# A change to a kernel

A Trainium2 kernel in raw Bass. Each change is traced through the code before it is run; then its result is given, and at the end why.

## The inputs

From the reference program:

~~~python
kernel_name = 'mk_gps_d1_gnn_r8_894e48'
~~~

The reference program's inputs, by name, type and shape:

~~~text
x: float32 [12500, 256]
src: int32 [212500]
dst: int32 [212500]
L0_gnn_W_gcn: float32 [256, 256]
L0_gnn_b_gcn: float32 [256]
L0_gnn_W_V: float32 [256, 256]
L0_mix_w_qkv: float32 [1536, 256]
L0_mix_w_out: float32 [256, 512]
L0_mix_b_out: float32 [256]
L0_ffn_sW1: float32 [256, 256]
L0_ffn_sb1: float32 [256]
L0_ffn_sW2: float32 [256, 128]
L0_ffn_sb2: float32 [128]
L0_ffn_sW3: float32 [128, 256]
L0_ffn_sb3: float32 [256]
L0_ffn_eW1: float32 [4, 256, 128]
L0_ffn_eb1: float32 [4, 128]
L0_ffn_eW2: float32 [4, 128, 64]
L0_ffn_eb2: float32 [4, 64]
L0_ffn_eW3: float32 [4, 64, 256]
L0_ffn_eb3: float32 [4, 256]
L0_ffn_gW: float32 [256, 4]
L0_ffn_gb: float32 [4]
~~~

## The kernel

This version passes the check below. Parts that the changes do not touch are left out, as marked.

~~~python
import math
from contextlib import ExitStack
import concourse.bass as bass
import numpy as np
from concourse import mybir
from concourse.bass import ds
F32, BF16, I32 = mybir.dt.float32, mybir.dt.bfloat16, mybir.dt.int32
ALU = mybir.AluOpType
ACT = mybir.ActivationFunctionType
AX = mybir.AxisListType.X
N, E = 12500, 212500
P = 128
NT = -(-N // P)
NPAD = NT * P
LAST = N - (NT - 1) * P
D = 256
K = 7
GE = K * P
NG = E // GE
TAILT = -(-(E - NG * GE) // P)
ET = NG * K + TAILT
W = 64
ZN = NPAD + W
HEADS, DH = 8, 64
INNER = HEADS * DH
NP = NT // 2
CH = 7
NCH = NT // CH
GP1 = NT
GPP = 3
NPL = (NG - GP1) // GPP
EPS_LN = 1e-5
EPS_NRM = 1e-12
BETA = 0.1
R9 = 3 * 3 * 5
LB = 8
WH = -(-W // LB) + 1
DA = -(-NPAD // (LB * P))
BG = 3
NB = NG // BG
NCA = 12
T_ACT = 3
NWEIGHTS = 18
# ... lines 44 to 47 left out
def build(nc, x, src_t, dst_t, dst_rows, w_kvT, w_q, w_oT, w_V, w_gcn, b_gcn, b_out, sW1, eW1, sW2, eW2,
          sW3, eW3, gW, gb, h_bias, o_bias, c_ident, c_iota, c_rank, c_limit, c_pick, c_parts, c_low, c_trash, out):
    table = nc.dram_tensor("table", (NPAD, 3 * D), BF16, kind="Internal").ap()
    zsum = nc.dram_tensor("zsum", (NPAD + P, D), F32, kind="Internal").ap()
    ctx = ExitStack()
    with ctx:
        def sb(name, shape, dt=F32):
            return ctx.enter_context(nc.sbuf_tensor(name, shape, dt))
        def sem(name):
            return ctx.enter_context(nc.semaphore(name))
        zT = sb("zT", [P, 2, ZN])
        G = sb("G", [P, 2 * K, 3 * D], BF16)
# ... lines 60 to 162 left out
        pb = [ctx.enter_context(nc.psum_tensor(f"bank{i}", [P, 512], F32)) for i in range(8)]
        AGG = [pb[s][:, 0:2 * W].rearrange("p (c w) -> p c w", c=2) for s in range(2)]
        S = {n: sem("s_" + n) for n in (
# ... lines 166 to 169 left out
            "kn xk0 xk1 xkpad td tr tt k_ps v_ps sq vs chain_kv ks dots hth mid_w mid_p mid_d "
            "rs stand_v stand_p stand_s xf0 xf1 xf2 xf3 xfpad tf ttr ttf ag p12 vv ssq rr y st nb u tru ut gates lg eg gap ed w5 wt wtc "
            "h1 h1e wb h2 h2e h2w pout oo st0 st1 "
            "g_idx g_gat g_e g_ch g_sum g_copy g_sc g_zero g_clear g_ztr g_zld g_zcp g_oh g_ab g_dps").split()}
        def stand(e):
            e.sem_inc(S[{"Pool": "stand_p", "SP": "stand_s"}.get(e.engine.name, "stand_v")], 1)
# ... lines 176 to 191 left out
        def dve_onehot(dve, g, s, k=K):
            wait(dve, S["agg"], g - 1)
            nc.vector.tensor_tensor(oh[:, s, 0:k, :],
                                    dloc[:, ds(g * K, k)].unsqueeze(2).to_broadcast([P, k, W]),
                                    iota_w[:, :].unsqueeze(1).to_broadcast([P, k, W]),
                                    ALU.is_equal).then_inc(S["oh"], 1)
        def pe_group(pe, g, it, s, k=K):
            pe.wait_ge(S[f"gat{s}"], it * (16 * K) + 16 * k)
            pe.wait_ge(S["oh"], g + 1)
            wait(pe, S["acc"], g - 1)
            for j in range(k):
                for part in range(3):
                    for c in range(2):
                        o_ = part * D + c * P
                        last = nc.tensor.matmul(AGG[s][:, c, :], G[:, s * K + j, o_:o_ + P], oh[:, s, j, :],
                                                start=(j == 0 and part == 0 and c == 0),
                                                stop=(j == k - 1 and part == 2 and c == 1),
                                                skip_group_check=True)
            last.then_inc(S["agg"], 1)
        def dve_group_add(dve, g, s):
            dve.wait_ge(S["agg"], g + 1)
            wait(dve, S["acc"], g)
            b, = first_columns(base_i[0:1, ds(g, 1)], mybir.EngineType.DVE, NPAD)
            win = zT[:, :, ds(b, W)]
            nc.vector.tensor_tensor(win, win, AGG[s], ALU.add).then_inc(S["acc"], 1)
        def dve_polish(dve, v, guess, tmp, to, sem_, at_):
            V = nc.vector
# ... lines 219 to 224 left out
        KPS = (2, 7)
# ... lines 226 to 368 left out
        def act_a_scale(act, j, it, s):
            wait(act, S["ttr"], 2 * j)
            for t in range(2):
                act.wait_ge(S[f"xf{2 * s + t}"], it * 16 + 16)
                nc.scalar.activation(tf[:, t, :], xf[:, 2 * s + t, :], ACT.Identity,
                                     scale=c_[:, ds(2 * j + t, 1)],
                                     bias=cb[:, ds(2 * j + t, 1)]).then_inc(S["tf"], 1)
        def pe_a_transpose(pe, j):
            for t in range(2):
                pe.wait_ge(S["tf"], 2 * j + t + 1)
                wait(pe, S["vv"], 4 * j)
                for c in range(2):
                    last = nc.tensor.transpose(pb[2][:, t * 256 + c * P:t * 256 + c * P + P],
                                               tf[:, t, c * P:c * P + P], ident[:, :])
                last.then_inc(S["ttr"], 1)
        def act_a_transposed(act, j):
            wait(act, S["p12"], 2 * j)
            for t in range(2):
                act.wait_ge(S["ttr"], 2 * j + 2)
                nc.scalar.activation(ttf[:, t, :], pb[2][:, t * 256:t * 256 + 256],
                                     ACT.Copy).then_inc(S["ttf"], 1)
        def dve_a_sum(dve, j, groups):
            wait(dve, S["p12"], 2 * j)
            if groups is not None:
                wait(dve, S["acc"], groups)
            for t in range(2):
                dve.wait_ge(S["ttf"], 2 * j + t + 1)
                nc.vector.tensor_tensor(ag[:, t, :].rearrange("p (c n) -> p c n", c=2),
                                        ttf[:, t, :].rearrange("p (c n) -> p c n", c=2),
                                        zT[:, :, ds((2 * j + t) * P, P)], ALU.add).then_inc(S["ag"], 1)
        def pe_a(pe, j, t):
            pe.wait_ge(S["ag"], 2 * j + t + 1)
            pe.wait_ge(S["ttf"], 2 * j + 2)
            wait(pe, S["y"], 6 * j - 4)
            for c in range(2):
                nc.tensor.matmul(pb[2][:, t * D:t * D + D], ag[:, t, c * P:c * P + P], wg[:, c, :],
                                 start=(c == 0), stop=(c == 1))
            for c in range(2):
                last = nc.tensor.matmul(pb[3 + t][:, :], ttf[:, t, c * P:c * P + P], mp[:, c, :],
                                        start=(c == 0), stop=(c == 1))
            last.then_inc(S["p12"], 1)
        def dve_a_v(dve, j):
            for t in range(2):
                n = 2 * j + t
                dve.wait_ge(S["p12"], 2 * j + 2)
                wait(dve, S["rr"], 2 * j)
                nc.vector.scalar_tensor_tensor(vv[:, t, :], bB[:, :], dsq[:, ds(n, 1)], pb[2][:, t * D:t * D + D],
                                               ALU.mult, ALU.add).then_inc(S["vv"], 1)
                dve.wait_ge(S["vv"], 2 * n + 1)
                nc.vector.scalar_tensor_tensor(vv[:, t, :], pb[3 + t][:, 0:D], deg[:, ds(n, 1)], vv[:, t, :],
                                               ALU.mult, ALU.add).then_inc(S["vv"], 1)
        def act_a_relu(act, j):
            wait(act, S["y"], 6 * j)
            for t in range(2):
                n = 2 * j + t
                act.wait_ge(S["vv"], 2 * n + 2)
                nc.scalar.activation(rr[:, t, :], vv[:, t, :], ACT.Relu).then_inc(S["rr"], 1)
                act.wait_ge(S["rr"], n + 1)
                wait(act, S["ssq"], n)
                nc.scalar.activation(sqf, rr[:, t, :], ACT.Square,
                                     accum_out=ss[:, t:t + 1]).then_inc(S["ssq"], 1)
        NCOLS = 24
        NST = 12
        def dve_a_y1(dve, j, s):
            V, st, y = nc.vector, S["st"], S["y"]
            dve.wait_ge(S["ssq"], 2 * j + 2)
            V.tensor_tensor(lo, ss, tiny2[:, ds(j * 2, 2)], ALU.max).then_inc(st, 1)
            wait(dve, S["oo"], 2 * j - 2)
            for t in range(2):
                V.scalar_tensor_tensor(yy[:, s, t, :], pb[3 + t][:, D:2 * D], q[:, ds(2 * j + t, 1)],
                                       xf[:, 2 * s + t, :], ALU.mult, ALU.add).then_inc(y, 1)
            for t in range(2):
                dve.wait_ge(y, 6 * j + 1 + t)
                V.tensor_tensor(yy[:, s, t, :], yy[:, s, t, :], boB[:, :], ALU.add).then_inc(y, 1)
        def dve_a_y2(dve, j, s):
            V, st, y, b0 = nc.vector, S["st"], S["y"], NST * j
            dve.wait_ge(S["rs"], 4 * j + 2)
            dve_polish(dve, lo, rs0, nt_, inv, st, b0 + 1)
            dve.wait_ge(y, 6 * j + 4)
            for t in range(2):
                V.scalar_tensor_tensor(yy[:, s, t, :], rr[:, t, :], inv[:, t:t + 1], yy[:, s, t, :],
                                       ALU.mult, ALU.add).then_inc(y, 1)
            for t in range(2):
                dve.wait_ge(y, 6 * j + 5 + t)
                V.bn_stats(bnf[:, t, :], yy[:, s, t, :]).then_inc(st, 1)
            dve.wait_ge(st, b0 + 6)
            stand(dve)
            for t in range(2):
                V.bn_aggr(mvf[:, t, :], bnf[:, t, :]).then_inc(st, 1)
            dve.wait_ge(st, b0 + 8)
            V.tensor_scalar(vr, mvf[:, :, 1], EPS_LN, None, ALU.add).then_inc(st, 1)
        def dve_a_y3(dve, j):
            dve.wait_ge(S["rs"], 4 * j + 4)
            wait(dve, S["u"], 2 * j)
            dve_polish(dve, vr, rs1, nt_, rstd, S["st"], NST * j + 9)
            nc.vector.scalar_tensor_tensor(nb_, mvf[:, :, 0], -1.0, rstd, ALU.mult, ALU.mult).then_inc(S["nb"], 1)
        def act_a_norm1(act, j):
            act.wait_ge(S["st"], NST * j + 1)
            nc.scalar.activation(rs0, lo, ACT.Ln, scale=2.0 ** 20).then_inc(S["rs"], 1)
            act.wait_ge(S["rs"], 4 * j + 1)
            nc.scalar.activation(rs0, rs0, ACT.Exp, scale=-0.5, bias=lnb[:, :]).then_inc(S["rs"], 1)
        def act_a_norm2(act, j):
            act.wait_ge(S["st"], NST * j + 9)
            nc.scalar.activation(rs1, vr, ACT.Ln).then_inc(S["rs"], 1)
            act.wait_ge(S["rs"], 4 * j + 3)
            nc.scalar.activation(rs1, rs1, ACT.Exp, scale=-0.5).then_inc(S["rs"], 1)
        def act_a_u(act, j, s):
            wait(act, S["tru"], j)
            act.wait_ge(S["nb"], j + 1)
            for t in range(2):
                nc.scalar.activation(uu[:, t, :], yy[:, s, t, :], ACT.Identity, scale=rstd[:, t:t + 1],
                                     bias=nb_[:, t:t + 1]).then_inc(S["u"], 1)
        def pe_b_transpose(pe, j):
            pe.wait_ge(S["u"], 2 * j + 2)
            wait(pe, S["h2w"], 2 * j)
            for t in range(2):
                for c in range(2):
                    last = nc.tensor.transpose(pb[5][:, c * 256 + t * P:c * 256 + t * P + P],
                                               uu[:, t, c * P:c * P + P], ident[:, :])
            last.then_inc(S["tru"], 1)
        def act_b_transposed(act, j):
            act.wait_ge(S["tru"], j + 1)
            wait(act, S["h1"], 6 * j)
            nc.scalar.activation(uT, pb[5][:, :].rearrange("p (c n) -> p c n", c=2),
                                 ACT.Copy).then_inc(S["ut"], 1)
        H1PS = [pb[b][:, h * 256:h * 256 + 256] for b in (6, 7, 6) for h in range(2)]
        H2PS = [pb[7][:, 0:256], pb[7][:, 256:512], pb[6][:, 0:256]]
        WBPS = [pb[5][:, 0:256], pb[5][:, 256:512]]
        OPS = [pb[7][:, 0:256], pb[7][:, 256:512]]
        GPS = pb[5][:, 0:8].rearrange("p (t e) -> p t e", t=2)
        WTPS = pb[5][0:R9, 0:256]
        def pe_b_gates(pe, j):
            pe.wait_ge(S["ut"], j + 1)
            for t in range(2):
                for c in range(2):
                    last = nc.tensor.matmul(GPS[:, t, :], uT[:, c, t * P:t * P + P], gw[:, c, :],
                                            start=(c == 0), stop=(c == 1))
            last.then_inc(S["gates"], 1)
        def pe_b_first(pe, j, ms):
            for m in ms:
                if m == 0:
                    wait(pe, S["oo"], 2 * j)
                if m == 4:
                    pe.wait_ge(S["h1e"], 6 * j + 2)
                for c in range(2):
                    last = nc.tensor.matmul(H1PS[m], w1[:, c, m, :], uT[:, c, :],
                                            start=(c == 0), stop=(c == 1))
                last.then_inc(S["h1"], 1)
        def act_b_first(act, j, ms):
            for m in ms:
                act.wait_ge(S["h1"], 6 * j + m // 2 * 2 + 2)
                if m == 0:
                    wait(act, S["h2"], 3 * j)
                nc.scalar.activation(h1[:, m, :], H1PS[m], ACT.Relu, bias=hb[:, m:m + 1]).then_inc(S["h1e"], 1)
        NGATE = 21
        def dve_b_gate1(dve, j):
            ga = S["gap"]
            dve.wait_ge(S["gates"], j + 1)
            nc.vector.tensor_tensor(lg, GPS, gbB[:, :].rearrange("p (t e) -> p t e", t=2),
                                    ALU.add).then_inc(ga, 1)
            dve.wait_ge(ga, NGATE * j + 1)
            nc.vector.tensor_reduce(v2[0], lg, AX, ALU.max).then_inc(ga, 1)
            dve.wait_ge(ga, NGATE * j + 2)
            nc.vector.tensor_tensor(lg, lg, v2[0].unsqueeze(2).to_broadcast([P, 2, 4]),
                                    ALU.subtract).then_inc(ga, 1)
        def act_b_gate1(act, j):
            act.wait_ge(S["gap"], NGATE * j + 3)
            nc.scalar.activation(e_g, lg, ACT.Exp).then_inc(S["eg"], 1)
        def dve_b_gate2(dve, j):
            ga = S["gap"]
            n = [3]
            def chain(ins):
                ins.then_inc(ga, 1)
                n[0] += 1
                dve.wait_ge(ga, NGATE * j + n[0])
            V = nc.vector
            rk = rank[:, :].rearrange("p (t e) -> p t e", t=2)
            def bc(v):
                return v.unsqueeze(2).to_broadcast([P, 2, 4])
            dve.wait_ge(S["eg"], j + 1)
            chain(V.tensor_reduce(v2[1], e_g, AX, ALU.add))
            chain(V.reciprocal(v2[2], v2[1]))
            chain(V.tensor_tensor(gt, e_g, bc(v2[2]), ALU.mult))
            chain(V.tensor_reduce(v2[3], gt, AX, ALU.max))
            chain(V.tensor_tensor(t8, gt, bc(v2[3]), ALU.is_equal))
            chain(V.tensor_tensor(t8, t8, rk, ALU.mult))
            chain(V.tensor_reduce(v2[4], t8, AX, ALU.max))
            chain(V.tensor_tensor(o1, rk, bc(v2[4]), ALU.is_equal))
            chain(V.scalar_tensor_tensor(g2, o1, -4.0, gt, ALU.mult, ALU.add))
            chain(V.tensor_reduce(v2[5], g2, AX, ALU.max))
            V.tensor_tensor(v2[7], v2[5], v2[3], ALU.subtract).then_inc(S["lg"], 1)
            chain(V.tensor_tensor(t8, g2, bc(v2[5]), ALU.is_equal))
            chain(V.tensor_tensor(t8, t8, rk, ALU.mult))
            chain(V.tensor_reduce(v2[6], t8, AX, ALU.max))
            chain(V.tensor_tensor(o2, rk, bc(v2[6]), ALU.is_equal))
            assert n[0] == NGATE - 4
        def act_b_gate2(act, j):
            act.wait_ge(S["lg"], j + 1)
            nc.scalar.activation(v2[8], v2[7], ACT.Exp).then_inc(S["ed"], 1)
        def dve_b_gate3(dve, j):
            ga = S["gap"]
            V = nc.vector
            def bc(v):
                return v.unsqueeze(2).to_broadcast([P, 2, 4])
            dve.wait_ge(S["ed"], j + 1)
            V.tensor_scalar(v2[11], v2[8], 1.0, None, ALU.add).then_inc(ga, 1)
            dve.wait_ge(ga, NGATE * j + NGATE - 3)
            V.reciprocal(v2[9], v2[11]).then_inc(ga, 1)
            dve.wait_ge(ga, NGATE * j + NGATE - 2)
            V.tensor_tensor(o1, o1, bc(v2[9]), ALU.mult).then_inc(ga, 1)
            V.tensor_tensor(v2[10], v2[8], v2[9], ALU.mult).then_inc(ga, 1)
            dve.wait_ge(ga, NGATE * j + NGATE)
            V.tensor_tensor(o2, o2, bc(v2[10]), ALU.mult).then_inc(S["w5"], 1)
            dve.wait_ge(S["w5"], 6 * j + 1)
            V.tensor_tensor(w5[:, :, 0:4], o1, o2, ALU.add).then_inc(S["w5"], 1)
            dve.wait_ge(S["w5"], 6 * j + 2)
            wait(dve, S["wt"], j)
            def thrice(v):
                return v.unsqueeze(2).to_broadcast([P, 2, 3, 5])
            V.tensor_copy(w9[:, :, 0], thrice(w5)).then_inc(S["w5"], 1)
            dve.wait_ge(S["w5"], 6 * j + 3)
            V.tensor_tensor(w5r, w5, w9[:, :, 0, 0], ALU.subtract).then_inc(S["w5"], 1)
            dve.wait_ge(S["w5"], 6 * j + 4)
            V.tensor_copy(w9[:, :, 1], thrice(w5r)).then_inc(S["w5"], 1)
            dve.wait_ge(S["w5"], 6 * j + 5)
            V.tensor_tensor(w9[:, :, 2], thrice(w5r), w9[:, :, 1], ALU.subtract).then_inc(S["w5"], 1)
        def pe_b_weights(pe, j):
            pe.wait_ge(S["w5"], 6 * j + 6)
            for t in range(2):
                last = nc.tensor.matmul(WTPS[:, t * P:t * P + P], w9[:, t].rearrange("p i j e -> p (i j e)"),
                                        ident_b[:, :], start=True, stop=True)
            last.then_inc(S["wt"], 1)
        def dve_b_weights(dve, j):
            dve.wait_ge(S["wt"], j + 1)
            wait(dve, S["pout"], 2 * j)
            nc.vector.tensor_copy(wT[0:R9, :], WTPS).then_inc(S["wtc"], 1)
        def pe_b_second(pe, j):
            pe.wait_ge(S["wtc"], j + 1)
            pe.wait_ge(S["h1e"], 6 * j + 6)
            for r in range(2):
                last = nc.tensor.matmul(WBPS[r], pick_b[:, r, :], wT[0:R9, :], start=True, stop=True)
            last.then_inc(S["wb"], 1)
            for c in range(2):
                last = nc.tensor.matmul(H2PS[0], w2s[:, c, :], h1[:, c, :], start=(c == 0), stop=(c == 1))
            last.then_inc(S["h2"], 1)
            for r in range(2):
                for e in range(2):
                    last = nc.tensor.matmul(H2PS[1 + r][e * 64:e * 64 + 64, :], w2e[:, 2 * r + e, :],
                                            h1[:, 2 + 2 * r + e, :], start=True, stop=True)
                last.then_inc(S["h2"], 1)
        def act_b_second(act, j):
            wait(act, S["pout"], 2 * j)
            for m in range(3):
                act.wait_ge(S["h2"], 3 * j + max(m, 1) + 1)
                nc.scalar.activation(h2[:, m, :], H2PS[m], ACT.Relu, bias=hb[:, 6 + m:7 + m]).then_inc(S["h2e"], 1)
        def dve_b_second(dve, j):
            dve.wait_ge(S["wb"], j + 1)
            for r in range(2):
                dve.wait_ge(S["h2e"], 3 * j + 2 + r)
                nc.vector.tensor_tensor(h2[:, 1 + r, :], h2[:, 1 + r, :], WBPS[r], ALU.mult).then_inc(S["h2w"], 1)
        def pe_b_out(pe, j):
            pe.wait_ge(S["h2e"], 3 * j + 3)
            pe.wait_ge(S["h2w"], 2 * j + 2)
            for t in range(2):
                o_ = t * P
                nc.tensor.matmul(OPS[t], h2[:, 0, o_:o_ + P], w3[:, 0, :], start=True, stop=False)
                nc.tensor.matmul(OPS[t], wT[0:R9, o_:o_ + P], ob9[:, :], start=False, stop=False)
                for r in range(2):
                    last = nc.tensor.matmul(OPS[t], h2[:, 1 + r, o_:o_ + P], w3[:, 1 + r, :],
                                            start=False, stop=(r == 1))
                last.then_inc(S["pout"], 1)
        def dve_b_out(dve, j, it, s):
            wait(dve, S[f"st{s}"], it * 32)
            for t in range(2):
                dve.wait_ge(S["pout"], 2 * j + 2)
                nc.vector.tensor_tensor(oo[:, s, t, :], yy[:, s, t, :], OPS[t], ALU.add).then_inc(S["oo"], 1)
        def sp_b_out(sp, j, s, last=False):
            for t in range(2):
                sp.wait_ge(S["oo"], 2 * j + t + 1)
                stand(sp)
                rows = LAST if last and t == 1 else P
                sp.dma_start(out[ds((2 * j + t) * P, rows), :], oo[0:rows, s, t, :]).then_inc(S[f"st{s}"], 16)
        g_row_i = arena[:, 5400:5528].bitcast(I32)
        g_row, g_cmp = arena[:, 5528:5656], arena[:, 5656:5784]
# ... lines 653 to 660 left out
        GD = 11
        g_oha = G[:, 0:4, :].rearrange("p k f -> p (k f)")[:, 0:GD * P].rearrange("p (k n) -> p k n", k=GD)
        g_ohb = G[:, 4:8, :].rearrange("p k f -> p (k f)")[:, 0:GD * P].rearrange("p (k n) -> p k n", k=GD)
        deg_dram = nc.dram_tensor("deg_dram", (1, DA * P * LB), F32, kind="Internal").ap()
# ... lines 665 to 672 left out
        def pairs_with_groups(engine, step):
            step(0, 0, 0)
            step(1, 0, 1)
            with engine.Fori(1, NPL // 2 - 1) as it:
                step(it * 2, it, 0)
                step(it * 2 + 1, it, 1)
            step(NPL - 2, NPL // 2 - 1, 0)
            step(NPL - 1, NPL // 2 - 1, 1)
        def pairs_alone(engine, step):
            step(0, 0, 0)
            step(1, 0, 1)
            with engine.Fori(1, NP // 2 - 1) as it:
                step(it * 2, it, 0)
                step(it * 2 + 1, it, 1)
            for j in range(NP - 3, NP):
                step(j, j // 2, j % 2)
        def group_at(j, it, s, n):
            return j * GPP + (GP1 + n), it * GPP + (GP1 + GPP * s + n) // 2, (GPP * s + n) % 2
        def choose(engine, fast, general):
            engine.wait_ge(S["flag"], 1)
            f = engine.value_load(flag_i[0:1, 0:1], min_val=0, max_val=1)
            with engine.If(f == 0):
                fast()
            with engine.Else():
                general()
        NSPLIT = 6
        def constant(i, value):
            return isinstance(i, int) and i == value
# ... lines 701 to 779 left out
            def load_kv(i, s):
                if not constant(i, NT - 2) and not constant(i, NT - 1):
                    sp_kv_x(sp, i + 2, s, constant(i, NT - 3))
# ... lines 783 to 804 left out
                def pair(j, it, s):
                    sp_a(sp, j + 2, s)
                    for n in range(GPP):
                        g, turn, slot = group_at(j, it, s, n)
                        sp_group_idx(sp, g + 2, turn + 1, slot)
                        if n == 0 and not constant(j, 0):
                            sp_b_out(sp, j - 1, 1 - s)
# ... lines 812 to 918 left out
            def fast():
                for s in range(2):
                    pool_group(pool, s, 0, s)
                with pool.Fori(1, NG // 2) as it:
                    pool_group(pool, it * 2, it, 0)
                    pool_group(pool, it * 2 + 1, it, 1)
                pool_group(pool, NG - 1, NG // 2, 0)
                pool_group(pool, NG, NG // 2, 1, TAILT)
# ... lines 927 to 945 left out
        def _(act):
# ... lines 947 to 951 left out
                def settle():
                    act.wait_ge(S["ast"], c * (2 * CH + 3) + n[0])
# ... lines 954 to 971 left out
                wait(act, S["t_r1"], c - 1)
                for k in range(T_ACT):
                    n = c * CH + k
                    nc.scalar.activation(tc[:, s, k, :], xc[:, s, k, :], ACT.Identity,
                                         scale=c_[:, ds(n, 1)], bias=cb[:, ds(n, 1)]).then_inc(S["t_ra"], 1)
            def t_first(c, it, s):
                act.wait_ge(S["t_ra"], c * T_ACT + T_ACT)
                act.wait_ge(S["t_rp"], c * (CH - T_ACT) + (CH - T_ACT))
                wait(act, S[f"t_out{s}"], it * 16)
                nc.scalar.activation(tb[:, s, :, 0:D], tc[:, s, :, :], ACT.Copy).then_inc(S["t_hi"], 1)
            def t_second(c, s):
                act.wait_ge(S["t_r1"], c + 1)
                nc.scalar.activation(tb[:, s, :, D:2 * D], rc, ACT.Copy).then_inc(S["t_mid"], 1)
            act.preload_act_table_set("natural_log_exp_and_others")
            sums(0, 0, 0)
            sums(1, 0, 1)
            with act.Fori(1, NCA // 2) as it:
                sums(it * 2, it, 0)
                sums(it * 2 + 1, it, 1)
            def guess(v, to, scale=1.0, bias=0.0):
                nc.scalar.activation(to, v, ACT.Ln, scale=scale).then_inc(S["colg"], 1)
                n[0] += 1
                act.wait_ge(S["colg"], n[0])
                nc.scalar.activation(to, to, ACT.Exp, scale=-0.5, bias=bias).then_inc(S["colg"], 1)
                n[0] += 1
            n = [0]
            act.wait_ge(S["consts_made"], 3)
            act.wait_ge(S["cols"], 1)
            guess(a_var, a_gs)
            act.wait_ge(S["cols"], 7)
            guess(a_m, a_gn, 2.0 ** 20, lnb[:, :])
            act.wait_ge(S["deg_c"], 1)
            guess(deg[:, :], a_gd)
            act.wait_ge(S["cols"], NCOLS)
            t_scale(0, 0, 0)
            t_first(0, 0, 0)
            t_scale(1, 0, 1)
            t_second(0, 0)
            t_first(1, 0, 1)
            with act.Fori(1, NCH // 2 - 1) as it:
                for s in range(2):
                    t_scale(it * 2 + s, it, s)
                    t_second(it * 2 + (s - 1), 1 - s)
                    t_first(it * 2 + s, it, s)
            for c in (NCH - 2, NCH - 1):
                t_scale(c, c // 2, c % 2)
                t_second(c - 1, (c - 1) % 2)
                t_first(c, c // 2, c % 2)
            t_second(NCH - 1, 1)
            def kv(i, it, s):
                if not constant(i, NT - 1):
                    act_kv_transposed(act, i + 1, 1 - s)
                act_kv(act, i, s)
                if not (constant(i, NT - 1) or constant(i, NT - 2)):
                    act_kv_scale(act, i + 2, it + 1, s)
                act_kv_norm(act, i)
            def pairs_begin():
                act_a_scale(act, 0, 0, 0)
                act_a_transposed(act, 0)
                act_a_scale(act, 1, 0, 1)
                act_a_relu(act, 0)
                act_a_norm1(act, 0)
                act_a_transposed(act, 1)
                act_a_norm2(act, 0)
                act_a_u(act, 0, 0)
            def pair(j, it, s):
                more = not constant(j, NP - 1)
                act_b_transposed(act, j)
                if more:
                    act_a_relu(act, j + 1)
                act_b_gate1(act, j)
                act_b_first(act, j, (0, 1))
                if more and not constant(j, NP - 2):
                    act_a_scale(act, j + 2, it + 1, s)
                act_b_gate2(act, j)
                act_b_first(act, j, (2, 3, 4, 5))
                if more:
                    act_a_norm1(act, j + 1)
                    if not constant(j, NP - 2):
                        act_a_transposed(act, j + 2)
                act_b_second(act, j)
                if more:
                    act_a_norm2(act, j + 1)
                    act_a_u(act, j + 1, 1 - s)
            def keys():
                act.wait_ge(S["zclear"], NCH)
                act_kv_scale(act, 0, 0, 0)
                act_kv_scale(act, 1, 0, 1)
                act_kv_transposed(act, 0, 0)
                tiles_in_pairs(act, kv)
                act.wait_ge(S["mid_d"], 11)
                pairs_begin()
            def fast():
                keys()
                pairs_with_groups(act, pair)
                for j in range(NPL, NP):
                    pair(j, j // 2, j % 2)
            def general():
                keys()
                pairs_alone(act, pair)
            choose(act, fast, general)
        @block.vector
        def _(dve):
            V = nc.vector
            def chain(signal):
                n = [0]
                def run(ins):
                    ins.then_inc(S[signal], 1)
                    n[0] += 1
                    dve.wait_ge(S[signal], n[0])
                return run
            step = chain("base_f")
            dve.wait_ge(S["dst"], 16)
            step(V.tensor_copy(dst_f, dst_i))
            step(V.tensor_copy(base_f, dst_f[0:1, ::K]))
            step(V.tensor_copy(base_i[:, :], base_f))
            step(V.tensor_scalar(high_t, base_i[:, :], LB.bit_length() - 1, None, ALU.logical_shift_right))
            step(V.tensor_copy(high_f, high_t))
            step(V.tensor_copy(high_i[:, :], high_f))
            dve.wait_ge(S["base_b"], 2)
            bases = pb[7][:, 0:NG + 1]
            step(V.tensor_tensor(dst_f[:, 0:NG * K].rearrange("p (g k) -> p g k", k=K),
                                 dst_f[:, 0:NG * K].rearrange("p (g k) -> p g k", k=K),
                                 bases[:, 0:NG].unsqueeze(2).to_broadcast([P, NG, K]), ALU.subtract))
            step(V.tensor_scalar(dst_f[:, NG * K:ET], dst_f[:, NG * K:ET], bases[:, NG:NG + 1], None,
                                 ALU.subtract))
            step(V.tensor_copy(dloc[:, :], dst_f))
            step(V.tensor_reduce(mx[:, 0:1], dst_f, AX, ALU.max))
            step(V.tensor_reduce(mx[:, 1:2], dst_f, AX, ALU.min))
            step(V.tensor_scalar(mx[:, 1:2], mx[:, 1:2], -1.0, None, ALU.mult))
            step(V.tensor_scalar(mx[:, 2:3], mx[:, 0:1], -(W - 1.0), mx[:, 1:2], ALU.add, ALU.max))
            dve.wait_ge(S["const"], 64)
            step(V.tensor_tensor(lim, lim, base_f, ALU.subtract))
            step(V.tensor_reduce(mx[0:1, 3:4], lim, AX, ALU.max))
            V.tensor_tensor(mx[0:1, 2:3], mx[0:1, 2:3], mx[0:1, 3:4], ALU.max).then_inc(S["range_v"], 1)
            dve.wait_ge(S["range_t"], 1)
            step = chain("flag_c")
            step(V.tensor_reduce(mx[0:1, 4:5], pb[7][0:1, 256:256 + P], AX, ALU.max))
            step(V.tensor_scalar(mx[0:1, 5:6], mx[0:1, 4:5], 0.0, None, ALU.is_gt))
            V.tensor_copy(flag_i[:, :], mx[0:1, 5:6]).then_inc(S["flag"], 1)
            V.tensor_copy(iota_w[:, :], iota[:, 0:W]).then_inc(S["iota_w"], 1)
            dve.wait_ge(S["iota_w"], 1)
            dve.wait_ge(S["consts_made"], 3)
            def degrees_onehots():
                step = chain("deg_oh")
                highs = pb[6][:, 0:NG + 1]
                step(V.tensor_scalar(part_i, dst_i, LB - 1, None, ALU.bitwise_and))
                step(V.tensor_copy(lo_b, part_i))
                step(V.tensor_scalar(part_i, dst_i, LB.bit_length() - 1, None, ALU.logical_shift_right))
                step(V.tensor_copy(dst_f, part_i))
# ... lines 1122 to 1206 left out
            def polish(v, guess, to):
                dve_polish(dve, v, guess, a_t, to, S["cols"], n[0])
                n[0] += 3
# ... lines 1210 to 1212 left out
            step(V.tensor_tensor(a_t, var, a_sd, ALU.mult))
            step(V.scalar_tensor_tensor(a_t, a_t, float(D), a_sd, ALU.mult, ALU.mult))
            step(V.tensor_scalar(a_m, a_t, EPS_NRM ** 2, None, ALU.max))
            dve.wait_ge(S["colg"], 4)
            polish(a_m, a_gn, a_rn)
            step(V.tensor_tensor(a_m, a_m, a_rn, ALU.mult))
            choose(dve, degrees_collect, lambda: dve.nop())
            dve.wait_ge(S["deg_t"], 2)
            V.tensor_scalar(deg[:, :], pb[6][:, 0:NT], 1.0, None, ALU.add).then_inc(S["deg_c"], 1)
            dve.wait_ge(S["deg_c"], 1)
            dve.wait_ge(S["colg"], 6)
            polish(deg[:, :], a_gd, a_di)
            step(V.tensor_tensor(dsq[:, :], deg[:, :], a_di, ALU.mult))
            step(V.tensor_tensor(q[:, :], a_m, dsq[:, :], ALU.mult))
            step(V.tensor_tensor(q2[:, :], q[:, :], q[:, :], ALU.mult))
            step(V.tensor_scalar(q264[:, :], q2[:, :], 1.0 / DH, None, ALU.mult))
            step(V.tensor_scalar(tiny2[:, :], deg[:, :], EPS_NRM ** 2, None, ALU.mult))
            step(V.tensor_tensor(a_t, a_sd, a_rn, ALU.mult))
            step(V.tensor_tensor(c_[:, :], a_t, a_di, ALU.mult))
            step(V.scalar_tensor_tensor(cb[:, :], mean, -1.0, c_[:, :], ALU.mult, ALU.mult))
            step(V.tensor_tensor(cD[:, :], c_[:, :], deg[:, :], ALU.mult))
            step(V.tensor_tensor(cbD[:, :], cb[:, :], deg[:, :], ALU.mult))
            assert n[0] == NCOLS, n[0]
            def rest(c, s):
                dve.wait_ge(S["t_hi"], c + 1)
                wait(dve, S["t_lo"], c)
                V.tensor_tensor(rc, tc[:, s, :, :], tb[:, s, :, 0:D], ALU.subtract).then_inc(S["t_r1"], 1)
            def third(c, s):
                dve.wait_ge(S["t_mid"], c + 1)
                V.tensor_tensor(tb[:, s, :, 2 * D:3 * D], rc, tb[:, s, :, D:2 * D],
                                ALU.subtract).then_inc(S["t_lo"], 1)
            rest(0, 0)
            third(0, 0)
            rest(1, 1)
            third(1, 1)
            with dve.Fori(1, NCH // 2) as it:
                for s in range(2):
                    rest(it * 2 + s, s)
                    third(it * 2 + s, s)
            dve.wait_ge(S["t_lo"], NCH)
            def clear():
                V.memset(bd, 0.0).then_inc(S["zero_l"], 1)
                step = chain("split")
                part = ks[0:R9, 0, 0:P].bitcast(BF16)
                step(V.tensor_copy(ident_b[:, :], ident[:, :]))
                step(V.tensor_copy(pick_b[:, :, :], pick[:, :, :]))
                for i in range(3):
                    step(V.tensor_copy(part, ob[:, :]))
                    if i == 0:
                        step(V.tensor_scalar(ob9[:, :], part, parts[:, 0:1], None, ALU.mult))
                    else:
                        step(V.scalar_tensor_tensor(ob9[:, :], part, parts[:, i:i + 1], ob9[:, :], ALU.mult, ALU.add))
                    if i < 2:
                        step(V.tensor_tensor(ob[:, :], ob[:, :], part, ALU.subtract))
                dve.wait_ge(S["zclear"], NCH)
            def pad_kv(i):
                if constant(i, NT - 3):
                    dve.wait_ge(S["td"], 2 * (NT - 2))
                    V.memset(xk[:, 1, :], 0.0).then_inc(S["xkpad"], 1)
            def pad_a(j):
                if constant(j, NP - 3):
                    dve.wait_ge(S["y"], 6 * (NP - 2))
                    V.memset(xf[:, 1, :], 0.0).then_inc(S["xfpad"], 1)
            def pairs_begin(groups):
                dve_a_sum(dve, 0, groups)
                dve_a_v(dve, 0)
                dve_a_y1(dve, 0, 0)
                dve_a_y2(dve, 0, 0)
                dve_a_y3(dve, 0)
                dve_a_sum(dve, 1, groups)
            def tiles(kv):
                kv(0, 0, 0)
                kv(1, 0, 1)
                with dve.Fori(1, NP - 2) as it:
                    kv(it * 2, it, 0)
                    kv(it * 2 + 1, it, 1)
                for i in range(NT - 4, NT):
                    kv(i, i // 2, i % 2)
            def pair(j, it, s, grouped):
                more = not constant(j, NP - 1)
                g0 = group_at(j, it, s, 0)[0]
                slot = s
                pad_a(j)
                if grouped:
                    dve_group_add(dve, g0, slot)
                    dve_onehot(dve, g0 + 2, slot)
                if more:
                    dve_a_v(dve, j + 1)
                dve_b_gate1(dve, j)
                dve_b_gate2(dve, j)
                dve_b_gate3(dve, j)
                if grouped:
                    dve_group_add(dve, g0 + 1, 1 - slot)
                    dve_onehot(dve, g0 + 3, 1 - slot)
                if more:
                    dve_a_y1(dve, j + 1, 1 - s)
                dve_b_weights(dve, j)
                if more:
                    dve_a_y2(dve, j + 1, 1 - s)
                dve_b_second(dve, j)
                if more:
                    dve_a_y3(dve, j + 1)
                if grouped:
                    dve_group_add(dve, g0 + 2, slot)
                    dve_onehot(dve, g0 + 4, slot, TAILT if constant(j, NPL - 1) else K)
                if more and not constant(j, NP - 2):
                    dve_a_sum(dve, j + 2, g0 + 3 if grouped else None)
                dve_b_out(dve, j, it, s)
            def fast():
                clear()
                dve_onehot(dve, 0, 0)
                def kv(i, it, s):
                    dve_onehot(dve, i + 1, 1 - s)
                    pad_kv(i)
                    dve_kv(dve, i, s)
                    dve_group_add(dve, i, s)
                tiles(kv)
                dve_mid(dve)
                dve_onehot(dve, GP1 + 1, (GP1 + 1) % 2)
                pairs_begin(GP1)
                pairs_with_groups(dve, lambda j, it, s: pair(j, it, s, True))
                dve_group_add(dve, NG - 1, 0)
                dve_group_add(dve, NG, 1)
                dve.wait_ge(S["acc"], NG + 1)
                for j in range(NPL, NP):
                    pair(j, j // 2, j % 2, False)
            def general():
                V.memset(tc[:, 0, :, :], 0.0).then_inc(S["g_zero"], 1)
                dve.wait_ge(S["zclear"], NCH)
                dve.wait_ge(S["g_clear"], 16 * (NCH + 3))
                def tile(i):
                    ch = [0]
                    def step(ins):
                        ins.then_inc(S["g_ch"], 1)
                        ch[0] += 1
                        dve.wait_ge(S["g_ch"], i * 7 + ch[0])
                    dve.wait_ge(S["g_idx"], i * 48 + 48)
                    step(V.tensor_copy(g_row, g_row_i))
                    step(V.tensor_copy(g_dst, idx[:, 0, 1:2]))
                    V.tensor_scalar(g_eq, g_row, g_dst, None, ALU.is_equal).then_inc(S["g_e"], 1)
                    step(V.scalar_tensor_tensor(g_cmp, g_row, g_dst, low, ALU.is_equal, ALU.mult))
                    step(V.tensor_reduce(g_cnt, g_cmp, AX, ALU.max))
                    step(V.tensor_tensor(g_tgt, trash, g_dst, ALU.subtract))
                    step(V.scalar_tensor_tensor(g_tgt, g_tgt, g_cnt, g_dst, ALU.mult, ALU.add))
                    step(V.tensor_copy(g_tgt_i, g_tgt))
                    dve.wait_ge(S["g_sum"], i + 1)
                    V.tensor_copy(g_sum, pb[0][:, 0:D]).then_inc(S["g_copy"], 1)
                tile(0)
                with dve.Fori(1, ET) as i:
                    tile(i)
                def back(n):
                    dve.wait_ge(S["g_ztr"], n + 1)
                    V.tensor_copy(zT[:, :, ds(n * P, P)],
                                  pb[1][:, 0:D].rearrange("p (c n) -> p c n", c=2)).then_inc(S["g_zcp"], 1)
                back(0)
                with dve.Fori(1, NT) as n:
                    back(n)
                dve.wait_ge(S["g_zcp"], NT)
                clear()
                def kv(i, it, s):
                    pad_kv(i)
                    dve_kv(dve, i, s)
                tiles(kv)
                dve_mid(dve)
                pairs_begin(None)
                pairs_alone(dve, lambda j, it, s: pair(j, it, s, False))
            choose(dve, fast, general)
        @block.tensor
        def _(pe):
            T = nc.tensor
            pe.wait_ge(S["consts_made"], 3)
            pe.wait_ge(S["base_f"], 2)
            T.matmul(pb[7][:, 0:NG + 1], ones[0:1, :], base_f, start=True, stop=True).then_inc(S["base_b"], 1)
            pe.wait_ge(S["base_f"], 5)
            T.matmul(pb[6][:, 0:NG + 1], ones[0:1, :], high_f, start=True, stop=True).then_inc(S["base_b"], 1)
            pe.wait_ge(S["const"], 64)
            pe.wait_ge(S["range_v"], 1)
            T.transpose(pb[7][0:1, 256:256 + P], mx[:, 2:3], ident[:, :]).then_inc(S["range_t"], 1)
            def degrees_fast():
                def count(b, s, groups=BG, k=K):
                    pe.wait_ge(S["deg_oh"], b * 2 + (NSPLIT + 2))
                    wait(pe, S["deg_cp"], b - 1)
                    for g in range(groups):
                        for j in range(k):
                            last = T.matmul(pb[s][0:LB, g * WH:(g + 1) * WH], oh_lo[:, s, g * K + j, :],
                                            oh_hi[:, s, g * K + j, :], start=(j == 0), stop=(j == k - 1))
                    last.then_inc(S["deg_ps"], 1)
                count(0, 0)
                count(1, 1)
                with pe.Fori(1, NB // 2) as it:
                    count(it * 2, 0)
                    count(it * 2 + 1, 1)
                count(NB - 1, 0)
                count(NB, 1, 1, TAILT)
                pe.wait_ge(S["deg_sum"], BG - 1)
                for a in range(DA):
                    last = T.transpose(pb[6][:, a * LB:(a + 1) * LB], deg_8[:, 0, a * P:(a + 1) * P],
                                       ident[0:LB, 0:LB])
                last.then_inc(S["deg_t"], 1)
                pe.wait_ge(S["deg_98"], 16)
                T.transpose(pb[6][:, 0:NT], deg_98, ident[0:NT, 0:NT]).then_inc(S["deg_t"], 1)
            def degrees_general():
                def count(i):
                    pe.wait_ge(S["g_oh"], i * 2 + 2)
                    for k in range(GD):
                        last = T.matmul(pb[6][:, 0:NT], g_ohb[:, k, :], g_oha[:, k, 0:NT], start=first and k == 0,
                                        stop=False, skip_group_check=True)
                    last.then_inc(S["g_dps"], 1)
                first = True
                count(0)
                first = False
                with pe.Fori(1, ET // GD) as i:
                    count(i)
                pe.wait_ge(S["g_dps"], ET // GD)
                T.nop().then_inc(S["deg_t"], 2)
            choose(pe, degrees_fast, degrees_general)
            def start_sums():
                pe.wait_ge(S["zero_l"], 1)
                pe.wait_ge(S["wcent"], 3)
                for bank in (4, 5):
                    T.matmul(pb[bank][:, :], bd[:, 0, :], wkv[:, 0, 0:INNER], start=True, stop=False,
                             skip_group_check=True).then_inc(S["psum0"], 1)
                pe_kv_transpose(pe, 0, 0)
            def tiles(grouped):
                def kv(i, it, s):
                    if not constant(i, NT - 1):
                        pe_kv_transpose(pe, i + 1, 1 - s)
                    pe_kv(pe, i, s)
                    if not constant(i, 0):
                        pe_dots(pe, i - 1, 1 - s)
                    pe_hth(pe, i, s)
                    if grouped:
                        pe_group(pe, i, it, s)
                tiles_in_pairs(pe, kv)
                pe_dots(pe, NT - 1, 1)
            def pair(j, it, s, grouped):
                more = not constant(j, NP - 1)
                at_ = [group_at(j, it, s, n) for n in range(GPP)]
                if more:
                    pe_a(pe, j + 1, 0)
                if grouped:
                    pe_group(pe, *at_[0])
                if more:
                    pe_a(pe, j + 1, 1)
                pe_b_transpose(pe, j)
                pe_b_gates(pe, j)
                pe_b_first(pe, j, (0, 1))
                if grouped:
                    pe_group(pe, *at_[1])
                pe_b_first(pe, j, (2, 3, 4, 5))
                if more and not constant(j, NP - 2):
                    pe_a_transpose(pe, j + 2)
                pe_b_weights(pe, j)
                pe_b_second(pe, j)
                if grouped:
                    pe_group(pe, *at_[2])
                pe_b_out(pe, j)
            def fast():
                start_sums()
                tiles(True)
                pe_mid(pe)
                pe_a_transpose(pe, 0)
                for t in range(2):
                    pe_a(pe, 0, t)
                pe_a_transpose(pe, 1)
                pairs_with_groups(pe, lambda j, it, s: pair(j, it, s, True))
                pe_group(pe, NG - 1, NG // 2, 0)
                pe_group(pe, NG, NG // 2, 1, TAILT)
                for j in range(NPL, NP):
                    pair(j, j // 2, j % 2, False)
            def general():
                def tile(i):
                    pe.wait_ge(S["g_gat"], i * 16 + 16)
                    pe.wait_ge(S["g_e"], i + 1)
                    wait(pe, S["g_copy"], i)
                    for part in range(3):
                        last = T.matmul(pb[0][:, 0:D], g_eq, G[:, 0, part * D:part * D + D],
                                        start=(part == 0), stop=(part == 2))
                    last.then_inc(S["g_sum"], 1)
                tile(0)
                with pe.Fori(1, ET) as i:
                    tile(i)
                def back(n):
                    pe.wait_ge(S["g_zld"], n * 16 + 16)
                    wait(pe, S["g_zcp"], n)
                    for c in range(2):
                        last = T.transpose(pb[1][:, c * P:c * P + P], g_z[:, c * P:c * P + P], ident[:, :])
                    last.then_inc(S["g_ztr"], 1)
                back(0)
                with pe.Fori(1, NT) as n:
                    back(n)
                start_sums()
                tiles(False)
                pe_mid(pe)
                pe_a_transpose(pe, 0)
                for t in range(2):
                    pe_a(pe, 0, t)
                pe_a_transpose(pe, 1)
                pairs_alone(pe, lambda j, it, s: pair(j, it, s, False))
            choose(pe, fast, general)
def kernel(x, src, dst, L0_gnn_W_gcn, L0_gnn_b_gcn, L0_gnn_W_V, L0_mix_w_qkv, L0_mix_w_out, L0_mix_b_out,
           L0_ffn_sW1, L0_ffn_sb1, L0_ffn_sW2, L0_ffn_sb2, L0_ffn_sW3, L0_ffn_sb3, L0_ffn_eW1, L0_ffn_eb1,
           L0_ffn_eW2, L0_ffn_eb2, L0_ffn_eW3, L0_ffn_eb3, L0_ffn_gW, L0_ffn_gb):
    import concourse.bacc as _bacc
    from concourse.bass_utils import run_bass_kernel_spmd as _run
    def edge_tiles(a, fill):
        a = np.asarray(a)
        whole = a[:NG * GE].reshape(NG, P, K).transpose(1, 0, 2).reshape(P, NG * K)
        tail = np.full(TAILT * P, fill, a.dtype)
        tail[:E - NG * GE] = a[NG * GE:]
        return np.concatenate([whole, tail.reshape(TAILT, P).T], axis=1)
    dst_t = edge_tiles(dst, N)
    limit = np.zeros((1, NG + 1), np.float32)
    for j in range(NPL):
        for n in range(GPP):
            limit[0, GP1 + GPP * j + n] = 2 * P * (j + 2)
    limit[0, GP1 + GPP * NPL:] = 2 * P * (NPL + 2)
    pick = np.zeros((3, 3, 5, 2, P), np.float32)
    which = np.zeros((3, 3, 5, 3), np.float32)
    for i in range(3):
        which[:, i, :, i] = 1.0
    for e in range(4):
        pick[:, 0, e, e // 2, (e % 2) * 64:(e % 2) * 64 + 64] = 1.0
    w_qkv = np.asarray(L0_mix_w_qkv)
    arrays = {
        "x": x, "src_t": edge_tiles(src, 0), "dst_t": dst_t, "dst_rows": dst_t.T,
        "w_kvT": w_qkv[INNER:].T, "w_q": w_qkv[:INNER], "w_oT": np.asarray(L0_mix_w_out).T,
        "w_V": L0_gnn_W_V, "w_gcn": L0_gnn_W_gcn, "b_gcn": np.asarray(L0_gnn_b_gcn)[None],
        "b_out": np.asarray(L0_mix_b_out)[None], "sW1": L0_ffn_sW1, "eW1": L0_ffn_eW1, "sW2": L0_ffn_sW2,
        "eW2": L0_ffn_eW2, "sW3": L0_ffn_sW3, "eW3": np.asarray(L0_ffn_eW3).reshape(4 * 64, D),
        "gW": L0_ffn_gW, "gb": np.asarray(L0_ffn_gb)[None],
        "h_bias": np.concatenate([np.asarray(a).reshape(-1, P) for a in (
            L0_ffn_sb1, L0_ffn_eb1, L0_ffn_sb2, L0_ffn_eb2)], axis=0).T,
        "o_bias": np.tile(np.concatenate([np.asarray(L0_ffn_eb3), np.asarray(L0_ffn_sb3)[None]], axis=0), (9, 1)),
        "c_ident": np.eye(P, dtype=np.float32), "c_iota": np.arange(P, dtype=np.float32)[None],
        "c_rank": np.array([[4, 3, 2, 1, 4, 3, 2, 1]], np.float32), "c_limit": limit, "c_pick": pick.reshape(R9, 2, P),
        "c_parts": which.reshape(R9, 3),
        "c_low": np.tril(np.ones((P, P), np.float32), -1),
        "c_trash": (NPAD + np.arange(P, dtype=np.float32))[:, None],
    }
    nc = _bacc.Bacc("TRN2", target_bir_lowering=False, num_devices=1)
    feed, args = {}, []
    for name, a in arrays.items():
        a = np.ascontiguousarray(a)
        feed[f"in_{name}"] = a
        args.append(nc.dram_tensor(f"in_{name}", a.shape, mybir.dt.from_np(a.dtype), kind="ExternalInput").ap())
    args.append(nc.dram_tensor("out_rows", (N, D), F32, kind="ExternalOutput").ap())
    build(nc, *args)
    return _run(nc, [feed], core_ids=[0]).results[0]["out_rows"]
~~~

## The check

Each version is built for the chip and then run in the instruction-level simulator with its race detector on. The run must end, and the outputs must be finite and agree with the reference within bounds. A version can fail by a data race, a semaphore race, a deadlock, NaN or inf, wrong values, a read of memory that it has not written, or a refusal by the build. The simulator fills memory that was never written with NaN and refuses most reads of bytes that still belong to an earlier tile. The race detector takes semaphore waits and drains, with what follows from them, as order. Queue order serves between TensorE's matmuls and transposes, except in the row-tile case below; on another engine it does not order a compute instruction's write after an earlier compute instruction's read, whatever the distance. It also counts as data races, when nothing orders them, two engines on one PSUM bank and 32-partition quadrant, reads included; two matmuls from different row tiles of one tiling mode into one bank and quadrant; and two Pool instructions in which different Q7 cores both read or both write the same 16 partitions, the cores being counted from each operand's start partition. A wait on an engine's compute instruction covers its earlier compute instructions. Most reads of SBUF or PSUM bytes last written under another tensor's name are refused, padding included.

## Change 1, to the kernel above

~~~diff
--- before.py
+++ after.py
@@ -448,6 +448,8 @@
             for t in range(2):
                 V.scalar_tensor_tensor(yy[:, s, t, :], rr[:, t, :], inv[:, t:t + 1], yy[:, s, t, :],
                                        ALU.mult, ALU.add).then_inc(y, 1)
+        def dve_a_stats(dve, j, s):
+            V, st, y, b0 = nc.vector, S["st"], S["y"], NST * j
             for t in range(2):
                 dve.wait_ge(y, 6 * j + 5 + t)
                 V.bn_stats(bnf[:, t, :], yy[:, s, t, :]).then_inc(st, 1)
@@ -1037,20 +1039,20 @@
             def pair(j, it, s):
                 more = not constant(j, NP - 1)
                 act_b_transposed(act, j)
-                if more:
-                    act_a_relu(act, j + 1)
                 act_b_gate1(act, j)
-                act_b_first(act, j, (0, 1))
                 if more and not constant(j, NP - 2):
                     act_a_scale(act, j + 2, it + 1, s)
                 act_b_gate2(act, j)
-                act_b_first(act, j, (2, 3, 4, 5))
+                act_b_first(act, j, (0, 1, 2, 3))
+                if more:
+                    act_a_relu(act, j + 1)
+                act_b_first(act, j, (4, 5))
                 if more:
                     act_a_norm1(act, j + 1)
+                act_b_second(act, j)
+                if more:
                     if not constant(j, NP - 2):
                         act_a_transposed(act, j + 2)
-                act_b_second(act, j)
-                if more:
                     act_a_norm2(act, j + 1)
                     act_a_u(act, j + 1, 1 - s)
             def keys():
@@ -1278,6 +1280,7 @@
                 dve_a_v(dve, 0)
                 dve_a_y1(dve, 0, 0)
                 dve_a_y2(dve, 0, 0)
+                dve_a_stats(dve, 0, 0)
                 dve_a_y3(dve, 0)
                 dve_a_sum(dve, 1, groups)
             def tiles(kv):
@@ -1293,24 +1296,24 @@
                 g0 = group_at(j, it, s, 0)[0]
                 slot = s
                 pad_a(j)
+                dve_b_gate1(dve, j)
+                dve_b_gate2(dve, j)
+                dve_b_gate3(dve, j)
                 if grouped:
                     dve_group_add(dve, g0, slot)
                     dve_onehot(dve, g0 + 2, slot)
+                dve_b_weights(dve, j)
                 if more:
                     dve_a_v(dve, j + 1)
-                dve_b_gate1(dve, j)
-                dve_b_gate2(dve, j)
-                dve_b_gate3(dve, j)
                 if grouped:
                     dve_group_add(dve, g0 + 1, 1 - slot)
                     dve_onehot(dve, g0 + 3, 1 - slot)
                 if more:
                     dve_a_y1(dve, j + 1, 1 - s)
-                dve_b_weights(dve, j)
-                if more:
                     dve_a_y2(dve, j + 1, 1 - s)
                 dve_b_second(dve, j)
                 if more:
+                    dve_a_stats(dve, j + 1, 1 - s)
                     dve_a_y3(dve, j + 1)
                 if grouped:
                     dve_group_add(dve, g0 + 2, slot)
@@ -1450,23 +1453,24 @@
                 at_ = [group_at(j, it, s, n) for n in range(GPP)]
                 if more:
                     pe_a(pe, j + 1, 0)
+                pe_b_gates(pe, j)
                 if grouped:
                     pe_group(pe, *at_[0])
                 if more:
                     pe_a(pe, j + 1, 1)
-                pe_b_transpose(pe, j)
-                pe_b_gates(pe, j)
                 pe_b_first(pe, j, (0, 1))
                 if grouped:
                     pe_group(pe, *at_[1])
                 pe_b_first(pe, j, (2, 3, 4, 5))
+                pe_b_weights(pe, j)
+                pe_b_second(pe, j)
                 if more and not constant(j, NP - 2):
                     pe_a_transpose(pe, j + 2)
-                pe_b_weights(pe, j)
-                pe_b_second(pe, j)
                 if grouped:
                     pe_group(pe, *at_[2])
                 pe_b_out(pe, j)
+                if more:
+                    pe_b_transpose(pe, j + 1)
             def fast():
                 start_sums()
                 tiles(True)
@@ -1475,6 +1479,7 @@
                 for t in range(2):
                     pe_a(pe, 0, t)
                 pe_a_transpose(pe, 1)
+                pe_b_transpose(pe, 0)
                 pairs_with_groups(pe, lambda j, it, s: pair(j, it, s, True))
                 pe_group(pe, NG - 1, NG // 2, 0)
                 pe_group(pe, NG, NG // 2, 1, TAILT)
@@ -1508,6 +1513,7 @@
                 for t in range(2):
                     pe_a(pe, 0, t)
                 pe_a_transpose(pe, 1)
+                pe_b_transpose(pe, 0)
                 pairs_alone(pe, lambda j, it, s: pair(j, it, s, False))
             choose(pe, fast, general)
 def kernel(x, src, dst, L0_gnn_W_gcn, L0_gnn_b_gcn, L0_gnn_W_V, L0_mix_w_qkv, L0_mix_w_out, L0_mix_b_out,
~~~

### Trace

1. Hunks in order.
   - `dve_a_y2` is split. The bn_stats/bn_aggr/vr part becomes `dve_a_stats` (bnf, mvf, vr, `st`, `y`).
   - ACT `pair`: `act_a_relu` moves behind `act_b_first` m=0..3, gate2 comes before all of first, and `act_a_transposed(j+2)` comes after `act_b_second`.
   - DVE begin calls the stats.
   - DVE `pair`: gates come first, then group add g0, `dve_b_weights`, `dve_a_v(j+1)`. Stats follow `dve_b_second`.
   - PE `pair`: gates are early, weights/second precede `pe_a_transpose(j+2)` (bank 2), and `pe_b_transpose(j+1)` (bank 5) ends the pair. Both prologues gain `pe_b_transpose(pe, 0)`.

2. Are the `st` counts intact? Per pair: y1 gives 1, y2's polish reaches b0+4, bn_stats b0+6, bn_aggr b0+8, vr b0+9, y3's polish b0+12. Only `h2w` increments fall in the gap. `dve_a_stats` defines V, st, y and b0 itself and waits y 6j+5+t. `NST = 12` holds.

3. Prologue deadlock? `pe_b_transpose(0)` needs u ≥ 2. ACT reaches `act_a_u(0)` after `act_a_transposed(1)`, needing ttr ≥ 4 from `pe_a_transpose(1)`, which is earlier on PE. DVE supplies nb ≥ 1 in y3(0) with no wait on tru. It completes. Its bank 5 write against the partly hidden mid phase: the u wait follows nb, which DVE issues after `dve_mid`, and ACT's u follows its `mid_d` wait. Both engines' earlier bank 5 readers are covered.

4. Middle pair j=10, followed across engines.
   - PE `pe_a(11,0)` needs ag 23, ttf 24, y 62, all made in pair 9. Gates need ut 11, from tru 11 issued at the end of PE pair 9.
   - ACT scale(12) needs ttr 24, from `pe_a_transpose(11)` in pair 9. gate2 needs lg 11, which DVE reaches using gates 11 and eg 11. first 0..3 needs h1 62 and 64.
   - PE m=4 needs h1e 62, which ACT provides before relu.
   - DVE `dve_b_weights(10)` needs wt 11. PE weights sits after group 1 (g0+1), whose oh and acc were supplied in pair 9. No cycle.
   - `dve_a_v(11)` needs p12 24, given by `pe_a(11,1)`. ACT relu(11) needs vv 48, y 66 (pair 9), then first 4,5.
   - PE second needs wtc 11 and h1e 66: available. The transpose for 12 needs vv 48 and tf 26: available.
   - DVE y1(11) needs ssq 24, y2 needs rs 46. ACT norm1(11) precedes second(10). `dve_b_second(10)` needs h2e 33, which ACT second gives before any stats wait.
   - ACT transposed(12) needs ttr 26. norm2(11) needs st 141, after DVE b_second. y3 needs rs 48, u(11) needs nb 12, and PE transpose(11) needs u 24 and h2w 22. No cycle.

5. Group chain: PE group g0+2 needs oh g0+3 and acc g0+1. DVE issues both before b_weights, whose `wt` producer is PE weights, ahead of group 2. `dve_onehot(g0+3)` needs agg g0+2, from group 1. `a_sum` keeps its acc wait of g0+3, so zT limits are unchanged.

6. Does bank 5 collide now? `pe_b_transpose(j+1)` overwrites WBPS, GPS and WTPS. `wait(pe, S["h2w"], 2 * j)` evaluates to 2j+2, so DVE's last WBPS read is done, and ACT's read of bank 5 for uT j is done through ut. `uT` itself is rewritten only after h1 6j+6.

7. Banks 6 and 7: ACT reads m=0,1 in bank 6 while PE writes m=2,3 in bank 7; m=4 waits h1e 6j+2. ACT reads of bank 7 follow h1 6j+4, and PE next writes bank 7 in second, after h1e 6j+6. `pe_b_out` waits h2e 3j+3.

8. Bank 2 with ACT transposed(j+2): transposes wait vv 4j+8, so DVE reads are over, and `pe_a(j+2)` waits ttf. The ttf overwrite waits p12 2j+4; those matmuls waited on ag, covering `dve_a_sum(j+1)`.

9. SBUF reuse: rr written by relu(j+1) waits y 6j+6, after y2(j). vv waits rr 2j+2. uu waits tru j+1, the transpose of j. vr is closed by rs 4j+4 in y3(j), rs1 by st 12j+21 in norm2(j+1). yy waits oo 2j, and y3(j) waited u 2j. wT waits pout 2j, w9 waits wt j.

10. Ends. j=45 (last grouped) issues `pe_b_transpose(46)` before groups 236 and 237; u 94 comes from y3(46), ahead of DVE's trailing adds. j=48: `more` is false, so no transpose of 49. pad at j=46 waits y 282, reached in pair 45. `sp_a`, `sp_group_idx` and `pool_group` bodies are partly left out and their order is untouched.

11. No fault found. The riskiest new access is the early bank 5 transpose of pair j+1; the h2w wait in `pe_b_transpose` closes it. The forecast is that the check is passed.

Verdict before the run: it passes the check (chance of passing: 90 in 100).

### Result

The version passed the check.

## Why change 1 passed

A near version deadlocked:

~~~text
DeadlockException: Deadlock detected!
simulate(): machine quiescent with 11 timeline(s) still parked — deadlock:
  Core 0: DVE waits for PE, PE waits for DVE.
  The program has branches, so an instruction said to be still to come may never run.
  Core 0: DVE is stuck at I-4193 (TensorCopy, kernel.py:606): s_wt (Sem204) is 0 and must be >= 1. PE I-8074 (Matmult, kernel.py:600) would add 1, but comes 6 instructions after I-8066, where PE is stuck; 15 more instructions would add to it.
[cut]
~~~

From that version to this one:

~~~diff
--- before.py
+++ after.py
@@ -1050,8 +1050,8 @@
                 if more:
                     act_a_norm1(act, j + 1)
+                act_b_second(act, j)
+                if more:
                     if not constant(j, NP - 2):
                         act_a_transposed(act, j + 2)
-                act_b_second(act, j)
-                if more:
                     act_a_norm2(act, j + 1)
                     act_a_u(act, j + 1, 1 - s)
@@ -1463,8 +1463,8 @@
                     pe_group(pe, *at_[1])
                 pe_b_first(pe, j, (2, 3, 4, 5))
+                pe_b_weights(pe, j)
+                pe_b_second(pe, j)
                 if more and not constant(j, NP - 2):
                     pe_a_transpose(pe, j + 2)
-                pe_b_weights(pe, j)
-                pe_b_second(pe, j)
                 if grouped:
                     pe_group(pe, *at_[2])
~~~

The risky place is the new DVE order: `dve_b_weights(dve, j)` now stands before `dve_a_v(dve, j + 1)`. The first waits with `dve.wait_ge(S["wt"], j + 1)`. The second supplies the `vv` that `pe_a_transpose(pe, j + 2)` needs through `wait(pe, S["vv"], 4 * j)`, which is 4j+8 for pair j+2. Both engines take their queues in order, so PE must issue `pe_b_weights(pe, j)` before that transpose, and this version does.

The near version had the transpose first. Its message shows DVE at the TensorCopy with `s_wt` 0, needing 1, so j=0. DVE had not reached `dve_a_v(1)`, so `vv` stood at 4 while the transpose of pair 2 needs 8. The Matmult I-8074 that would raise `wt` stood behind I-8066, where PE was stuck. I-8066 is likely in that transpose; the message names neither its opcode nor its semaphore.

The moved PE lines break this cycle. `pe_b_second` waits only `wtc` and `h1e`, and ACT raises `h1e` to 6j+6 before `act_b_second`. The rule comes from the code's waits and from in-order issue, and the message confirms that DVE and PE wait for each other, with DVE at `wt`; that PE waits for `vv` is read from the code.

On a chip. No chip run of this version is shown, and a pass in the simulator leaves that open.

The trace in hindsight. The forecast was right. Step 4 decided it: for j=10 it placed the producer of wt 11 ahead of the transpose needing vv 48, with `dve_a_v(11)` after `dve_b_weights(10)`, and found no cycle. It also found that group g0+1, which precedes the weights, has its `oh` and `acc` counts from pair 9; step 5 added that what group g0+2 needs of these is issued before `dve_b_weights`. The recounts hold: st 141, y 282, u 94, last grouped pair 45. Step 3's claim on earlier bank 5 readers rests partly on the left-out bodies of `dve_mid` and `pe_mid`, and step 10 leaves unseen bodies open; the pass settles these for the simulator only. Step 11 named bank 5 as the riskiest access, while the near run failed at the `wt`/`vv` order.

To carry over. When a block that waits on another engine is moved ahead of a block that feeds it, find the producer in that engine's queue and check that nothing before it waits for the postponed block.
